# A change to a kernel

A Trainium2 kernel in Tile. Each change is traced through the code before it is run; then its result is given, and at the end why.

## The inputs

From the reference program:

~~~python
kernel_name = 'mk_decoder_preln_d1_seqx_r4_195fe3'
~~~

The reference program's inputs, by name, type and shape:

~~~text
x: float32 [16, 128, 1024]
ctx_4096: float32 [16, 128, 1024]
L0_attn_Wq: float32 [1024, 1024]
L0_attn_Wk: float32 [1024, 256]
L0_attn_Wv: float32 [1024, 256]
L0_attn_Wo: float32 [1024, 1024]
L0_ffn_W_res: float32 [16, 1024]
L0_ffn_W_pre: float32 [4, 1024]
L0_ffn_W_post: float32 [4, 1024]
L0_ffn_H_res_base: float32 [4, 4]
L0_ffn_H_pre_base: float32 [4]
L0_ffn_H_post_base: float32 [4]
L0_ffn_gate: float32 [1]
L0_ffn_W_branch: float32 [256, 256]
~~~

## The kernel

This version passes the check below.

~~~python
import heapq
import math
from contextlib import ExitStack
import numpy as np
import concourse.bass as bass
import concourse.tile as tile
from concourse import mybir
from concourse._compat import with_exitstack
FP = mybir.dt.float32
FR = mybir.dt.float32r
BF = mybir.dt.bfloat16
AF = mybir.ActivationFunctionType
ALU = mybir.AluOpType
AX = mybir.AxisListType
PSUM = bass.MemoryType.PSUM
DRAM = bass.MemoryType.DRAM
B, L, D = 16, 128, 1024
NK = D // 128
HD, NH, NKV = 32, 32, 8
TG = 4
W = TG * 128
NQKV = D + 2 * NKV * HD
ENDS = [7, 13, 16]
TOPK = 9
ITERS = 50
REFRESH = 7
TAU = 0.1
LN_EPS = 1e-5
RMS_EPS = 1.1920929e-07
PERIOD = 33
T_S, T_MX, T_M, T_ST, T_PT, T_SUM, T_DIV, T_OUT = 0, 3.29, 13.22, 1.0, 2.56, 54.8, 422239.83, 5.08
T_LN, T_X, T_DEL, T_TOP, T_WT, T_X2, T_DLD = 7.24, 5, 0, 9.35, 3.53, 2.3, 1.0
T_Z, T_ZT, T_LT, T_LOG, T_XP, T_XPT = 15, 2.82, 0.76, 8.03, 14.22, 1.18
SKS, MIXS = [45.0, 257.52, 400.81, 8, 8, 8], [11.22, 56.61, 24.78, 4, 4, 4]
NB = dict(mz=2, mx=1, hm=1, z=1, pt=4, xt=3, sv=2, s=2, P=2, qn=1, kept=2, corr=2, wT=2, ch=2, c=3, R=2)
HEAD = [[], [0], [1], [1, 0]]
SPEC = [[0, 0, 0, 0], [1, 1, 1, 1], [1, 1, 1, 1], [1, 1, 1, 1]]
BATCHES = 16
NF, SQ = 2, 0
XPA, YA = 0, 2
NEWT = 1
ACC, RSA = 1, 0
T_FILL, T_SPEC = 39.7, 24.48
REUSE, LNA = 'tile', 11
SKPS = [3, 0, 0, 0, 0, 0]
BIG = 3.0e38
NEG = -1.0e30
FIRST = ["ident", "cos", "sin", "f_c", "f_u"]
SECOND = ["mask", "f_k", "f_w", "g", "ge", "go", "sel"]
def constant_matrices():
    m = {}
    inv = (1.0 / np.float32(500000.0) ** (np.arange(0, HD, 2, dtype=np.float32) / np.float32(HD))).astype(np.float32)
    freqs = (np.arange(L, dtype=np.float32)[:, None] * inv[None]).astype(np.float32)
    m["cos"] = np.repeat(np.cos(freqs).T, 8, 0)
    m["sin"] = np.repeat(np.sin(freqs).T, 8, 0)
    p = np.arange(128)
    m["mask"] = np.where(p[None] > p[:, None], NEG, 0.0)
    m["ident"] = np.eye(128)
    t, f = np.arange(128)[:, None], np.arange(64)[None]
    sign = (-1.0) ** t
    even = 2 * np.pi * ((t * f) % 128) / 128
    odd = 2 * np.pi * ((t * (2 * f + 1)) % 256) / 256
    im = -np.sin(even)
    im[:, :1] = sign
    m["f_k"] = np.concatenate([np.cos(even), im], 1)
    m["f_c"] = m["f_k"].copy()
    m["f_c"][127, 0] += 128
    m["f_w"] = np.concatenate([np.cos(odd), -np.sin(odd)], 1)
    m["f_u"] = m["f_w"].copy()
    m["f_u"][127] -= m["f_w"].sum(0)
    g = np.concatenate([np.cos(even), -np.sin(even)], 1).T * 2 / 128
    g[0], g[64] = 0, sign[:, 0] / 128
    m["g"] = g
    ge = np.concatenate([np.cos(even), np.sin(even)], 1).T / 128
    ge[0], ge[64] = 1 / 256, sign[:, 0] / 256
    m["ge"] = ge
    m["go"] = np.concatenate([np.cos(odd), np.sin(odd)], 1).T / 128
    m["sel"] = (p[:, None] % 32 == p[None]) * 1.0
    return np.ascontiguousarray(np.stack([m[k] for k in FIRST + SECOND], 1).astype(np.float32))
def constant_tokens():
    return np.repeat(np.eye(32, dtype=np.float32), 4, 0)
@with_exitstack
def tile_decoder(ctx: ExitStack, tc, x, cx, wqkv, wo, wlog, base, gate, wb, mats, toks, zero, eye4, out):
    nc = tc.nc
    ACT, DVE, POOL, PE, SP = nc.scalar, nc.vector, nc.gpsimd, nc.tensor, nc.sync
    ACT.preload_act_table_set("natural_log_exp_and_others")
    SPQ = (SP, ACT)[SQ]
    cpool = ctx.enter_context(tc.tile_pool(name="const", bufs=1))
    small = ctx.enter_context(tc.tile_pool(name="small", bufs=3))
    dram = ctx.enter_context(tc.tile_pool(name="dram", bufs=1, space=DRAM))
    ident = cpool.tile([128, 128], FP, name="ident")
    qd = [dram.tile([TG, 2, 4, 2, 128, 128], FP, name=f"qd{g}") for g in range(B // TG)]
    kd = [dram.tile([TG, 2, 2, 128, 128], FP, name=f"kd{g}") for g in range(B // TG)]
    vd = [dram.tile([128, 256], FP, name=f"vd{b}") for b in range(B)]
    sd = dram.tile([B, 2, 2, 128, D], FP, name="sd")
    def rsqrt(v, eps):
        ve = small.tile([128, 1], FP, name="ve")
        DVE.tensor_scalar_add(ve, v, eps)
        r = small.tile([128, 1], FP, name="r")
        ACT.activation(r, ve, AF.Ln)
        r0 = small.tile([128, 1], FP, name="r0")
        ACT.activation(r0, r, AF.Exp, scale=-0.5)
        h = small.tile([128, 1], FP, name="h")
        DVE.tensor_scalar(h, r0, ve, r0, ALU.mult, ALU.mult)
        DVE.tensor_scalar(h, h, -0.5, 1.5, ALU.mult, ALU.add)
        r1 = small.tile([128, 1], FP, name="r1")
        DVE.tensor_scalar_mul(r1, r0, h)
        return r1
    def layernorm(o, i):
        st = small.tile([128, 2, 6], FP, name="st")
        for n in range(2):
            DVE.bn_stats(st[:, n, :], i[:, n * 512 : (n + 1) * 512])
        mv = small.tile([128, 2], FP, name="mv")
        DVE.bn_aggr(mv, st)
        r = rsqrt(mv[:, 1:2], LN_EPS)
        DVE.tensor_scalar(o, i, mv[:, 0:1], r, ALU.subtract, ALU.mult)
        return mv[:, 1:2], r
    def layernorm_act(o, i, sums, norm):
        mean = small.tile([128, 1], FP, name="mean")
        DVE.tensor_scalar(mean, sums[:, 0:1], sums[:, 1:2], -1.0 / D, ALU.add, ALU.mult)
        var = small.tile([128, 1], FP, name="var")
        ACT.activation(o, i, AF.Square, bias=mean, accum_out=var)
        DVE.tensor_scalar_mul(var, var, 1.0 / D)
        r = rsqrt(var, LN_EPS)
        if norm:
            DVE.tensor_scalar_mul(mean, mean, r)
            ACT.activation(o, i, AF.Identity, bias=mean, scale=r)
        else:
            DVE.tensor_scalar(o, i, mean, r, ALU.add, ALU.mult)
        return var, r
    def over(a, n):
        return a.unsqueeze(2).to_broadcast([128, a.shape[1], n])
    def repeat(a, n):
        return a.unsqueeze(1).to_broadcast([128, n, a.shape[1]])
    context = ExitStack()
    p2 = context.enter_context(tc.tile_pool(name="att2", bufs=2, side="right"))
    ps_f = ctx.enter_context(tc.tile_pool(name="ps_f", bufs=3, space=PSUM))
    with ExitStack() as att:
        xp = att.enter_context(tc.tile_pool(name="xs", bufs=2))
        wp = att.enter_context(tc.tile_pool(name="w", bufs=1))
        ps_mm = att.enter_context(tc.tile_pool(name="ps_mm", bufs=5, space=PSUM))
        am = p2.tile([128, len(FIRST) - 1, 128], FP, name="am", bufs=1)
        A = {k: am[:, i, :] for i, k in enumerate(FIRST[1:])}
        wh = wp.tile([128, NK, NQKV], FR, name="wh")
        wl = wp.tile([128, NK, NQKV], FR, name="wl")
        nc.scalar.dma_start(out=ident, in_=mats[:, 0, :])
        nc.scalar.dma_start(out=am, in_=mats[:, 1 : len(FIRST), :])
        def weights(j, n):
            k, c = slice(n * 4, n * 4 + 4), slice(j * 256, (j + 1) * 256)
            raw = p2.tile([128, 4, 256], FP, name="raw", padded_shape=[128, 4, 256])
            (SP, nc.scalar)[n].dma_start(out=raw, in_=wqkv[j, n])
            ACT.copy(wh[:, k, c], raw)
            (DVE, POOL)[n].tensor_sub(wl[:, k, c], raw, wh[:, k, c].bitcast(FP))
        def transposed(b, xh, xl):
            xt = p2.tile([128, D], FP, name="xt")
            SP.dma_start(out=xt, in_=x[b])
            layernorm(xt, xt)
            at = slice(b % TG * 128, (b % TG + 1) * 128)
            for h in range(2):
                tp = ps_f.tile([128, 4, 128], FP, name="ps")
                for k in range(4):
                    PE.transpose(tp[:, k, :], xt[:, (4 * h + k) * 128 : (4 * h + k + 1) * 128], ident)
                ACT.copy(xh[h][:, :, at], tp)
                DVE.tensor_sub(xl[h][:, :, at], tp, xh[h][:, :, at].bitcast(FP))
        def spectra(b):
            cb = p2.tile([128, D], FP, name="raw")
            SP.dma_start(out=cb, in_=cx[b])
            for i, m in enumerate(("f_c", "f_u")):
                re, im = sd[b, i, 0], sd[b, i, 1]
                F = p2.tile([128, D], FP, name="F", bufs=NF)
                for n in range(2):
                    cols = slice(n * 512, (n + 1) * 512)
                    ps = ps_f.tile([128, 512], FP, name="ps")
                    PE.matmul(ps, lhsT=A[m], rhs=cb[:, cols], start=True, stop=True)
                    ACT.copy(F[:, cols], ps)
                SPQ.dma_start(out=re[0:64, :], in_=F[0:64, :])
                o = 1 - i
                if o:
                    SPQ.dma_start(out=re[64:65, :], in_=F[64:65, :])
                SPQ.dma_start(out=re[64 + o : 128, :], in_=F[o:64, :])
                for h in range(2):
                    SPQ.dma_start(out=im[64 * h + o : 64 * h + 64, :], in_=F[64 + o : 128, :])
        four = lambda a: a.rearrange("p (t l) -> p t l", t=TG)
        def rotated(xh, xl, col, d):
            xs = []
            for u in range(2):
                ps = ps_mm.tile([128, W], FP, name="mm")
                c = slice(col + u * 128, col + (u + 1) * 128)
                for k in range(NK):
                    h, r = xh[k // 4][:, k % 4, :], xl[k // 4][:, k % 4, :]
                    PE.matmul(ps, lhsT=wh[:, k, c], rhs=h, start=k == 0, stop=False)
                    PE.matmul(ps, lhsT=wh[:, k, c], rhs=r, start=False, stop=False)
                    PE.matmul(ps, lhsT=wl[:, k, c], rhs=h, start=False, stop=k == NK - 1)
                xs.append(ps)
            co, si = repeat(A["cos"], TG), repeat(A["sin"], TG)
            for u in range(2):
                a = p2.tile([128, W], FP, name="ra")
                DVE.tensor_mul(four(a), four(xs[0]), (co, si)[u])
                b = p2.tile([128, W], FP, name="rb")
                DVE.tensor_mul(four(b), four(xs[1]), (si, co)[u])
                POOL.tensor_tensor(a, a, b, (ALU.subtract, ALU.add)[u])
                hi = p2.tile([128, W], FR, name="hi")
                ACT.copy(hi, a)
                lo = p2.tile([128, W], FR, name="lo")
                POOL.tensor_sub(lo, a, hi.bitcast(FP))
                for i, o in enumerate((hi, lo)):
                    SP.dma_start(out=d[:, i, u].rearrange("b c t -> c b t"), in_=four(o.bitcast(FP)))
        def values(g, xh, xl):
            for t in range(TG):
                ps = ps_mm.tile([128, 256], FP, name="mm", padded_shape=[128, W])
                at = slice(t * 128, (t + 1) * 128)
                for k in range(NK):
                    h, r = xh[k // 4][:, k % 4, at], xl[k // 4][:, k % 4, at]
                    vh, vl = wh[:, k, D + 256 :], wl[:, k, D + 256 :]
                    PE.matmul(ps, lhsT=h, rhs=vh, start=k == 0, stop=False)
                    PE.matmul(ps, lhsT=r, rhs=vh, start=False, stop=False)
                    PE.matmul(ps, lhsT=h, rhs=vl, start=False, stop=k == NK - 1)
                v = p2.tile([128, 256], FP, name="v", bufs=1)
                ACT.copy(v, ps)
                SP.dma_start(out=vd[g * TG + t], in_=v)
        def tokens(g):
            xh = [xp.tile([128, 4, W], FR, name=f"xh{h}") for h in range(2)]
            xl = [xp.tile([128, 4, W], FR, name=f"xl{h}") for h in range(2)]
            for t in range(TG):
                transposed(g * TG + t, xh, xl)
                yield xh, xl
        done = [0]
        def more_spectra(n):
            for _ in range(n):
                if done[0] < B:
                    spectra(done[0])
                    done[0] += 1
        blocks = iter([(j, n) for j in (4, 5, 0, 1, 2, 3) for n in range(2)])
        def more_weights(n):
            for _ in range(n):
                if (j := next(blocks, None)) is not None:
                    weights(*j)
        SP.dma_start(out=sd[:, 0, 1, 0:128:64, :], in_=zero)
        for t, ahead in enumerate(tokens(0)):
            for what in HEAD[t]:
                (more_weights if what else more_spectra)(1)
        for g in range(B // TG):
            xh, xl = ahead
            coming = iter(tokens(g + 1) if g + 1 < B // TG else ())
            more_weights(2)
            rotated(xh, xl, D, kd[g])
            more_weights(2)
            values(g, xh, xl)
            for p in range(4):
                more_weights(2)
                rotated(xh, xl, p * 256, qd[g][:, :, p])
                more_spectra(SPEC[g][p])
                ahead = next(coming, None)
    wp = ctx.enter_context(tc.tile_pool(name="wo", bufs=1, reuse_waits=REUSE))
    q1 = ctx.enter_context(tc.tile_pool(name="seq1", bufs=1, reuse_waits=REUSE))
    q2 = ctx.enter_context(tc.tile_pool(name="seq2", bufs=2, reuse_waits=REUSE))
    q3 = ctx.enter_context(tc.tile_pool(name="seq3", bufs=3, reuse_waits=REUSE))
    late = []
    def q_late():
        if not late:
            more_spectra(B)
            context.close()
            late.append(ctx.enter_context(tc.tile_pool(name="late", bufs=1, side="right", reuse_waits=REUSE)))
        return late[0]
    sk = ctx.enter_context(tc.tile_pool(name="sink", bufs=1, reuse_waits=REUSE))
    ps_sc = ctx.enter_context(tc.tile_pool(name="ps_sc", bufs=2, space=PSUM, reuse_waits=REUSE))
    ps_av = ctx.enter_context(tc.tile_pool(name="ps_av", bufs=1, space=PSUM, reuse_waits=REUSE))
    ps_o = ctx.enter_context(tc.tile_pool(name="ps_o", bufs=1, space=PSUM, reuse_waits=REUSE))
    bm = wp.tile([128, len(SECOND), 128], FP, name="bm")
    M = {k: bm[:, i, :] for i, k in enumerate(SECOND)}
    base_sb = wp.tile([128, 24], FP, name="base_sb")
    gate_sb = wp.tile([128, 1], FP, name="gate_sb")
    toks_sb = wp.tile([128, 32], FP, name="toks_sb")
    eye_sb = wp.tile([128, 16], FP, name="eye_sb")
    wlog_sb = wp.tile([128, NK, 32], FP, name="wlog_sb")
    wb_sb = wp.tile([128, 2, 256], FP, name="wb_sb")
    woh = wp.tile([128, NK, D], FR, name="woh")
    wol = wp.tile([128, NK, D], FR, name="wol")
    identb = wp.tile([128, 128], BF, name="identb")
    maskb = wp.tile([128, 128], BF, name="maskb")
    ones = wp.tile([128, 32], FP, name="ones")
    KS = [wp.tile([98, NKV * 128], FR, name=f"ks{i}") for i in range(2)]
    SP.dma_start(out=bm, in_=mats[:, len(FIRST) :, :])
    nc.scalar.dma_start(out=base_sb, in_=base.partition_broadcast(128))
    nc.scalar.dma_start(out=gate_sb, in_=gate.partition_broadcast(128))
    nc.scalar.dma_start(out=toks_sb, in_=toks)
    nc.scalar.dma_start(out=eye_sb, in_=eye4.partition_broadcast(128))
    nc.scalar.dma_start(out=wlog_sb, in_=wlog.rearrange("(k p) n -> p k n", p=128))
    nc.scalar.dma_start(out=wb_sb, in_=wb.rearrange("(k p) n -> p k n", p=128))
    DVE.tensor_copy(identb, ident)
    DVE.tensor_copy(maskb, M["mask"])
    POOL.memset(ones, 1.0)
    NINTH = [wp.tile([128, 4, 8], FP, name=f"ninth{i}") for i in range(3)]
    for i in range(3):
        POOL.memset(NINTH[i], -BIG)
    turn = [0]
    two = wp.tile([128, 1], FP, name="two")
    POOL.memset(two, 2.0)
    for i in range(2):
        POOL.memset(KS[i][96:98, :].bitcast(FP), 1.0)
    def weights_out(c):
        raw = q2.tile([128, D], FP, name="sv", bufs=NB["sv"], padded_shape=[128, D])
        SP.dma_start(out=raw, in_=wo[c * 128 : (c + 1) * 128, :])
        ACT.copy(woh[:, c, :], raw)
        (DVE, POOL)[c % 2].tensor_sub(wol[:, c, :], raw, woh[:, c, :].bitcast(FP))
    sg = wp.tile([128, 1], FP, name="sg")
    DVE.tensor_scalar(sg, gate_sb, -1.0, 87.0, ALU.mult, ALU.min)
    ACT.activation(sg, sg, AF.Exp)
    DVE.tensor_scalar_add(sg, sg, 1.0)
    sig = wp.tile([128, 1], FP, name="sig")
    DVE.reciprocal(sig, sg)
    rest = wp.tile([128, 1], FP, name="rest")
    DVE.tensor_scalar(rest, sig, -1.0, 1.0, ALU.mult, ALU.add)
    diag = wp.tile([128, 16], FP, name="diag")
    DVE.tensor_scalar_mul(diag, eye_sb, rest)
    scale = 1.0 / math.sqrt(HD)
    max_d = [[dram.tile([2, 16, 128], FP, name=f"mx{b}_{f}") for f in range(2)] for b in range(B)]
    def keys(b):
        g, t = divmod(b, TG)
        ks = KS[b % 2]
        rows = kd[g][t].rearrange("i u (d h) t -> i (u d) (h t)", h=8)
        for r, i in enumerate((0, 1, 0)):
            SP.dma_start(out=ks[32 * r : 32 * r + 32, :].bitcast(FP), in_=rows[i])
        return ks
    def queries(b, f):
        g, t = divmod(b, TG)
        qs = q2.tile([98, 2, 1024], FR, name="qs")
        rows = qd[g][t, :, 2 * f : 2 * f + 2].rearrange("i p u (d h) t -> i (u d) p (h t)", h=8)
        for r, i in enumerate((0, 0, 1)):
            SP.dma_start(out=qs[32 * r : 32 * r + 32].bitcast(FP), in_=rows[i])
        return qs.rearrange("r p c -> r (p c)")
    def maxima(b, ks, qs, f):
        mx = small.tile([128, 16], FP, name="mx")
        for s in range(4):
            g = 4 * f + s
            sc = ps_sc.tile([128, 4, 128], FP, name="sc")
            PE.matmul(sc, lhsT=identb, rhs=repeat(maskb, 4), start=True, stop=False)
            for j in range(4):
                h = 4 * s + j
                PE.matmul(
                    sc[:, j, :],
                    lhsT=qs[0:96, h * 128 : (h + 1) * 128],
                    rhs=ks[0:96, g * 128 : (g + 1) * 128],
                    start=False,
                    stop=j == 3,
                )
            DVE.tensor_reduce(mx[:, 4 * s : 4 * s + 4], sc, AX.X, ALU.max)
            yield T_S
        yield T_MX
        tp = ps_sc.tile([16, 128], FP, name="sc", padded_shape=[128, 512])
        PE.transpose(tp, mx, ident)
        nh = q2.tile([16, 128], FR, name="nh")
        ACT.activation(nh, tp, AF.Copy, scale=-1.0)
        nl = q2.tile([16, 128], FR, name="nl")
        DVE.scalar_tensor_tensor(nl, tp, -1.0, nh.bitcast(FP), ALU.mult, ALU.subtract)
        for i, o in enumerate((nh, nl)):
            SP.dma_start(out=max_d[b][f][i], in_=o.bitcast(FP))
        SP.dma_start(out=qs[96:98, :].bitcast(FP), in_=max_d[b][f].rearrange("i h t -> i (h t)"))
    def attended(b, ks, qs, v, f):
        pts = []
        for s in range(4):
            g = 4 * f + s
            st = ps_sc.tile([128, 512], FP, name="sc")
            PE.matmul(
                st, lhsT=ks[:, g * 128 : (g + 1) * 128], rhs=qs[:, s * 512 : (s + 1) * 512], start=True, stop=True
            )
            pt = q3.tile([128, 4, 128], FP, name="pt", bufs=NB["pt"])
            ACT.activation(pt.rearrange("p j t -> p (j t)"), st, AF.Exp, scale=scale)
            POOL.affine_select(
                pt, pt, pattern=[[0, 4], [1, 128]], compare_op=ALU.is_ge, fill=0.0, base=0, channel_multiplier=-1
            )
            pts.append(pt)
            yield T_ST
        yield T_PT
        sm = ps_av.tile([128, 512], FP, name="sm")
        for s, pt in enumerate(pts):
            PE.matmul(sm[32 * s : 32 * s + 32, :], lhsT=ones, rhs=pt, start=True, stop=True)
        av = ps_av.tile([128, 512], FP, name="av")
        for s, pt in enumerate(pts):
            n = (4 * f + s) * HD
            PE.matmul(av[32 * s : 32 * s + 32, :], lhsT=v[:, n : n + HD], rhs=pt, start=True, stop=True)
        R = q2.tile([128, 512], FP, name="R", bufs=NB["R"])
        ACT.activation(R, sm, AF.Ln)
        ACT.activation(R, R, AF.Exp, scale=-1.0)
        c = q2.tile([128, 512], FP, name="c", bufs=NB["c"])
        if NEWT == 0:
            DVE.tensor_mul(c, R, av)
        elif NEWT == 1:
            DVE.scalar_tensor_tensor(c, R, -1.0, sm, ALU.mult, ALU.mult)
            DVE.scalar_tensor_tensor(R, c, 2.0, R, ALU.add, ALU.mult)
            DVE.tensor_mul(c, R, av)
        elif NEWT == 3:
            e = q2.tile([128, 512], FP, name="e", bufs=1)
            DVE.tensor_mul(e, R, sm)
            DVE.tensor_mul(c, R, av)
            DVE.scalar_tensor_tensor(c, e, -2.0, c, ALU.add, ALU.mult)
        else:
            e = q2.tile([128, 512], FP, name="e", bufs=1)
            DVE.tensor_mul(e, R, sm)
            DVE.tensor_mul(c, R, av)
            if NEWT == 2:
                ACT.activation(e, e, AF.Identity, bias=two, scale=-1.0)
            else:
                POOL.tensor_scalar(e, e, -1.0, 2.0, ALU.mult, ALU.add)
            POOL.tensor_mul(c, c, e)
        ch = q2.tile([128, 512], FR, name="ch", bufs=NB["ch"])
        ACT.copy(ch, c)
        cl = q2.tile([128, 512], FR, name="cl", bufs=NB["ch"])
        POOL.tensor_sub(cl, c, ch.bitcast(FP))
        return ch, cl
    def added(xt, n, ps, sums, sign=1.0):
        o = xt[:, n * 512 : (n + 1) * 512]
        DVE.scalar_tensor_tensor(o, ps, sign, o, ALU.mult, ALU.add, accum_out=sums[:, n : n + 1])
    def projected_out(xt, cs, n, sums):
        cols = slice(n * 512, (n + 1) * 512)
        ps = ps_o.tile([128, 512], FP, name="o")
        for k in range(NK):
            h, r = (a[:, (k % 4) * 128 : (k % 4 + 1) * 128] for a in cs[k // 4])
            PE.matmul(ps, lhsT=h, rhs=woh[:, k, cols], start=k == 0, stop=False)
            PE.matmul(ps, lhsT=r, rhs=woh[:, k, cols], start=False, stop=False)
            PE.matmul(ps, lhsT=h, rhs=wol[:, k, cols], start=False, stop=k == NK - 1)
        added(xt, n, ps, sums, -1.0 if NEWT == 3 else 1.0)
    def cross(b, i, of, m, cols):
        ps = ps_f.tile([128, 512], FP, name="ps")
        PE.matmul(ps, lhsT=M[m], rhs=of, start=True, stop=True)
        v = q2.tile([128, 2, 512], FP, name="sv", bufs=NB["sv"], padded_shape=[128, 2, 512])
        SP.dma_start(out=v, in_=sd[b, i, :, :, cols].rearrange("r p c -> p r c"))
        s = q_late().tile([128, 512], FP, name="s", bufs=NB["s"])
        ACT.copy(s[0:64, :], ps[64:128, :])
        ACT.activation(s[64:128, :], ps[0:64, :], AF.Copy, scale=-1.0)
        P = q_late().tile([128, 512], FP, name="P", bufs=NB["P"])
        DVE.tensor_mul(P, v[:, 0, :], ps)
        POOL.tensor_mul(s, s, v[:, 1, :])
        POOL.tensor_add(P, P, s)
        return P
    def delays(b, qn, cols):
        P = cross(b, 0, qn[:, cols], "f_k", cols)
        yield T_X
        cps = ps_f.tile([128, 4, 128], FP, name="ps")
        for i in range(4):
            PE.matmul(cps[:, i, :], lhsT=P[:, i * 128 : (i + 1) * 128], rhs=M["g"], start=True, stop=True)
        corr = q2.tile([128, 4, 128], FP, name="corr", bufs=NB["corr"])
        ACT.copy(corr, cps)
        top = small.tile([128, 4, 8], FP, name="top")
        kept = q2.tile([128, 4, 128], FP, name="kept", bufs=NB["kept"])
        for i in range(4):
            DVE.max(top[:, i, :], corr[:, i, :])
            DVE.match_replace(kept[:, i, :], top[:, i, :], corr[:, i, :], -BIG)
        ninth = NINTH[turn[0] % len(NINTH)]
        turn[0] += 1
        DVE.tensor_reduce(ninth[:, :, 0], kept, AX.X, ALU.max)
        neg = small.tile([128, 4], FP, name="neg")
        POOL.tensor_scalar_mul(neg, top[:, :, 0], -1.0)
        ex = small.tile([128, 4, TOPK], FP, name="ex")
        DVE.tensor_sub(ex[:, :, 0:8], top, top[:, :, 0:1].to_broadcast([128, 4, 8]))
        DVE.tensor_sub(ex[:, :, 8], ninth[:, :, 0], top[:, :, 0])
        ACT.activation(ex, ex, AF.Exp)
        rs = small.tile([128, 4], FP, name="rs")
        DVE.tensor_reduce(rs, ex, AX.X, ALU.add)
        DVE.reciprocal(rs, rs)
        for i in range(4):
            DVE.match_replace(kept[:, i, :], ninth[:, i, :], kept[:, i, :], -BIG)
            ACT.activation(corr[:, i, :], corr[:, i, :], AF.Exp, bias=neg[:, i : i + 1])
            if RSA:
                ACT.activation(corr[:, i, :], corr[:, i, :], AF.Copy, scale=rs[:, i : i + 1])
        if not RSA:
            POOL.tensor_mul(corr, corr, over(rs, 128))
        DVE.scalar_tensor_tensor(kept, kept, -BIG, corr, ALU.is_equal, ALU.mult)
        return kept
    def delayed(b, xt, cols, kept, sums):
        tp = ps_f.tile([128, 4, 128], FP, name="ps")
        for i in range(4):
            PE.transpose(tp[:, i, :], kept[:, i, :], ident)
        wT = q_late().tile([128, 512], FP, name="wT", bufs=NB["wT"])
        ACT.copy(wT, tp.rearrange("p i l -> p (i l)"))
        yield T_WT
        pe = cross(b, 0, wT, "f_k", cols)
        yield T_X2
        po = cross(b, 1, wT, "f_w", cols)
        yield T_X
        o = ps_f.tile([128, 512], FP, name="ps")
        PE.matmul(o, lhsT=M["ge"], rhs=pe, start=True, stop=False)
        PE.matmul(o, lhsT=M["go"], rhs=po, start=False, stop=True)
        added(xt, cols.start // 512, o, sums)
    xd = [dram.tile([128, D], FP, name=f"xd{b}") for b in range(B)]
    zd = [dram.tile([128, D], FP, name=f"zd{b}") for b in range(B)]
    hd = [dram.tile([128, 4, 4], FP, name=f"hd{b}") for b in range(B)]
    def logits(b, xt, lg, sums):
        if YA == 2:
            SP.dma_start(out=out[b], in_=xt)
        z = q_late().tile([128, D], FP, name="z", bufs=NB["z"])
        var, r = layernorm_act(z, xt, sums, LNA & 8) if LNA & 2 else layernorm(z, xt)
        SP.dma_start(out=zd[b], in_=z)
        ms = small.tile([128, 1], FP, name="ms")
        DVE.tensor_scalar(ms, r, var, r, ALU.mult, ALU.mult)
        r = rsqrt(ms, RMS_EPS)
        yield T_Z
        zT = q_late().tile([128, NK, 128], FP, name="zT")
        for h in range(2):
            tp = ps_f.tile([128, 4, 128], FP, name="ps")
            for k in range(4):
                PE.transpose(tp[:, k, :], z[:, (4 * h + k) * 128 : (4 * h + k + 1) * 128], ident)
            ACT.copy(zT[:, 4 * h : 4 * h + 4, :], tp)
        yield T_ZT
        ps = ps_f.tile([128, 128], FP, name="ps", padded_shape=[128, 512])
        for k in range(NK):
            s = slice(32 * (k % 4), 32 * (k % 4) + 32)
            PE.matmul(ps[s, :], lhsT=wlog_sb[:, k, :], rhs=zT[:, k, :], start=k < 4, stop=k >= 4)
        lT = q1.tile([128, 128], FP, name="lT")
        ACT.copy(lT, ps)
        yield T_LT
        ps = ps_f.tile([128, 24], FP, name="ps", padded_shape=[128, 512])
        PE.matmul(ps, lhsT=lT, rhs=M["sel"][:, 0:24], start=True, stop=True)
        DVE.scalar_tensor_tensor(lg, ps, r, base_sb, ALU.mult, ALU.add)
        return z
    def branch(b, xt, z, lg):
        hp = small.tile([128, 2, 4], FP, name="hp")
        l4 = lg[:, 16:24].rearrange("p (k n) -> p k n", k=2)
        mx = small.tile([128, 2], FP, name="mx2")
        DVE.tensor_reduce(mx, l4, AX.X, ALU.max)
        DVE.tensor_sub(hp, l4, mx.unsqueeze(2).to_broadcast([128, 2, 4]))
        ACT.activation(hp, hp, AF.Exp)
        DVE.tensor_reduce(mx, hp, AX.X, ALU.add)
        rx = small.tile([128, 2], FP, name="rx")
        DVE.reciprocal(rx, mx)
        DVE.tensor_mul(hp, hp, rx.unsqueeze(2).to_broadcast([128, 2, 4]))
        xp = q_late().tile([128, 256], FP, name="xp")
        if XPA:
            xs = q_late().tile([128, 2, 256], FP, name="xs")
            ACT.activation(xp, z[:, 0:256], AF.Copy, scale=hp[:, 0, 0:1])
            for n in range(1, 4):
                o = xs[:, n % 2, :]
                ACT.activation(o, z[:, n * 256 : (n + 1) * 256], AF.Copy, scale=hp[:, 0, n : n + 1])
                POOL.tensor_add(xp, xp, o)
        else:
            DVE.tensor_scalar_mul(xp, z[:, 0:256], hp[:, 0, 0:1])
            for n in range(1, 4):
                DVE.scalar_tensor_tensor(xp, z[:, n * 256 : (n + 1) * 256], hp[:, 0, n : n + 1], xp, ALU.mult, ALU.add)
        yield T_XP
        tp = ps_f.tile([128, 2, 128], FP, name="ps", padded_shape=[128, 4, 128])
        for k in range(2):
            PE.transpose(tp[:, k, :], xp[:, k * 128 : (k + 1) * 128], ident)
        xpT = q_late().tile([128, 2, 128], FP, name="xpT")
        ACT.copy(xpT, tp)
        yield T_XPT
        ps = ps_f.tile([128, 256], FP, name="ps", padded_shape=[128, 512])
        for k in range(2):
            PE.matmul(ps, lhsT=xpT[:, k, :], rhs=wb_sb[:, k, :], start=k == 0, stop=k == 1)
        if YA:
            ys = q_late().tile([128, 4, 256], FP, name="mx", bufs=NB["mx"])
            for i in range(4):
                ACT.activation(ys[:, i, :], ps, AF.Copy, scale=hp[:, 1, i : i + 1])
            if YA == 2:
                POOL.dma_start(out=out[b], in_=ys.rearrange("p i c -> p (i c)"), accum_op=ALU.add)
                return
            POOL.tensor_add(xt, xt, ys.rearrange("p i c -> p (i c)"))
        else:
            for i in range(4):
                o = xt[:, i * 256 : (i + 1) * 256]
                DVE.scalar_tensor_tensor(o, ps, hp[:, 1, i : i + 1], o, ALU.mult, ALU.add)
        SP.dma_start(out=out[b] if ACC else xd[b], in_=xt)
    def sinkhorn(Z, n, gi):
        flat = lambda a: a.rearrange("p t i j -> p (t i) j")
        turned = lambda a: a.rearrange("p t i j -> p t j i")
        of_cols = lambda a: a.unsqueeze(2).to_broadcast([128, n, 4, 4])
        uv = sk.tile([128, 2, n, 4], FP, name=f"uv{gi % 2}")
        un, vn = uv[:, 0], uv[:, 1]
        P = sk.tile([128, n, 4, 4], FP, name=f"P{gi % 2}")
        for rows in (True, False):
            m = sk.tile([128, n, 4], FP, name=f"m{gi % 2}")
            m_over = over(m.rearrange("p t i -> p (t i)"), 4)
            l = sk.tile([128, n, 4], FP, name=f"l{gi % 2}")
            if rows:
                DVE.tensor_reduce(m, Z, AX.X, ALU.max)
                DVE.tensor_sub(flat(P), flat(Z), m_over)
            else:
                DVE.tensor_sub(flat(P), flat(Z), over(un.rearrange("p t i -> p (t i)"), 4))
                DVE.tensor_reduce(m, turned(P), AX.X, ALU.max)
                DVE.tensor_sub(P, P, of_cols(m))
            ACT.activation(P, P, AF.Exp)
            DVE.tensor_reduce(l, P if rows else turned(P), AX.X, ALU.add)
            ACT.activation(l, l, AF.Ln)
            DVE.tensor_add(un if rows else vn, m, l)
        assert (ITERS - 1) % REFRESH == 0
        for block in range((ITERS - 1) // REFRESH):
            DVE.tensor_sub(flat(P), flat(Z), over(un.rearrange("p t i -> p (t i)"), 4))
            DVE.tensor_sub(P, P, of_cols(vn))
            ACT.activation(P, P, AF.Exp)
            prod = sk.tile([128, 2, n, 4], FP, name=f"prod{gi % 2}", bufs=2)
            for it in range(REFRESH):
                s = sk.tile([128, 2, n, 4], FP, name=f"s{gi % 2}", bufs=2)
                r = sk.tile([128, 2, n, 4], FP, name=f"r{gi % 2}", bufs=2)
                DVE.tensor_reduce(s[:, 0], P, AX.X, ALU.add)
                DVE.reciprocal(r[:, 0], s[:, 0])
                (POOL if SKPS[gi] & 1 else DVE).tensor_mul(flat(P), flat(P), over(r[:, 0].rearrange("p t i -> p (t i)"), 4))
                DVE.tensor_reduce(s[:, 1], turned(P), AX.X, ALU.add)
                DVE.reciprocal(r[:, 1], s[:, 1])
                (POOL if SKPS[gi] & 2 else DVE).tensor_mul(P, P, of_cols(r[:, 1]))
                if it == 0:
                    POOL.tensor_copy(prod, s)
                else:
                    POOL.tensor_mul(prod, prod, s)
            if block < (ITERS - 1) // REFRESH - 1:
                ACT.activation(prod, prod, AF.Ln)
                DVE.tensor_add(uv, uv, prod)
            yield SKS[gi]
        return P
    def mixed(bs, lg):
        n, gi = len(bs), ENDS.index(bs[-1] + 1)
        Z = sk.tile([128, n, 4, 4], FP, name=f"Z{gi % 2}")
        DVE.tensor_scalar_mul(Z.rearrange("p t i j -> p t (i j)"), lg[:, :, 0:16], 1.0 / TAU)
        H = (yield from sinkhorn(Z, n, gi)).rearrange("p t i j -> p t (i j)")
        DVE.scalar_tensor_tensor(H, H, sig, repeat(diag, n), ALU.mult, ALU.add)
        HT = sk.tile([128, n, 4, 4], FP, name=f"HT{gi % 2}")
        POOL.tensor_copy(HT, H.rearrange("p t (i j) -> p t j i", i=4))
        for t, b in enumerate(bs):
            SP.dma_start(out=hd[b], in_=HT[:, t])
        yield 4
        for t, b in enumerate(bs):
            hs = small.tile([128, 4, 4], FP, name="hs")
            SP.dma_start(out=hs, in_=hd[b].rearrange("(k t) j i -> (t j) k i", k=4))
            z = q_late().tile([128, 4, 256], FP, name="mz", bufs=NB["mz"])
            SP.dma_start(out=z, in_=zd[b].rearrange("(k t) (j c) -> (t j) k c", k=4, j=4))
            xt = q_late().tile([128, 4, 256], FP, name="mx", bufs=NB["mx"])
            if not ACC:
                SP.dma_start(out=xt, in_=xd[b].rearrange("(k t) (j c) -> (t j) k c", k=4, j=4))
            hm = q_late().tile([128, 4, 32, 4], FP, name="hm", bufs=NB["hm"])
            POOL.tensor_mul(
                hm,
                hs.unsqueeze(2).to_broadcast([128, 4, 32, 4]),
                toks_sb.unsqueeze(1).unsqueeze(3).to_broadcast([128, 4, 32, 4]),
            )
            for h in range(2):
                ps = ps_f.tile([128, 2, 256], FP, name="ps")
                for k in range(2):
                    PE.matmul(
                        ps[:, k, :],
                        lhsT=hm[:, 2 * h + k].rearrange("p t i -> p (t i)"),
                        rhs=z[:, 2 * h + k, :],
                        start=True,
                        stop=True,
                    )
                if ACC:
                    ACT.copy(xt[:, 2 * h : 2 * h + 2, :], ps)
                else:
                    DVE.tensor_add(xt[:, 2 * h : 2 * h + 2, :], xt[:, 2 * h : 2 * h + 2, :], ps)
            o = out[b].rearrange("(k t) (j c) -> (t j) k c", k=4, j=4)
            if ACC:
                POOL.dma_start(out=o, in_=xt, accum_op=ALU.add)
            else:
                SP.dma_start(out=o, in_=xt)
            yield MIXS[gi]
    groups = [list(range(a, e)) for a, e in zip([0, *ENDS], ENDS)]
    cols = [slice(0, 512), slice(512, 1024)]
    lgs = {}
    def batch(b):
        if b == 0:
            for c in range(NK):
                weights_out(c)
        ks = keys(b)
        QS = []
        for f in range(2):
            QS.append(queries(b, f))
            yield from maxima(b, ks, QS[f], f)
        v = q2.tile([128, 256], FP, name="v")
        SP.dma_start(out=v, in_=vd[b])
        yield T_M
        cs = []
        for f in range(2):
            cs.append((yield from attended(b, ks, QS[f], v, f)))
        yield T_SUM
        xt = q_late().tile([128, D], FP, name="xt", bufs=NB["xt"])
        SP.dma_start(out=xt, in_=x[b])
        sums = small.tile([128, 2], FP, name="sums", bufs=8)
        for n in range(2):
            projected_out(xt, cs, n, sums)
            yield T_OUT
        qn = q_late().tile([128, D], FP, name="qn", bufs=NB["qn"])
        layernorm_act(qn, xt, sums, LNA & 4) if LNA & 1 else layernorm(qn, xt)
        yield T_LN
        kept = []
        for c in cols:
            kept.append((yield from delays(b, qn, c)))
            yield T_DEL
        yield T_TOP
        sums = small.tile([128, 2], FP, name="sums", bufs=8)
        for c, k in zip(cols, kept):
            yield from delayed(b, xt, c, k, sums)
        yield T_DLD
        bs = next(bs for bs in groups if b in bs)
        if b == bs[0]:
            lgs[bs[0]] = sk.tile([128, len(bs), 24], FP, name="lg", bufs=2)
        lg = lgs[bs[0]][:, b - bs[0], :]
        z = yield from logits(b, xt, lg, sums)
        yield T_LOG
        yield from branch(b, xt, z, lg)
        if b == bs[-1]:
            yield 0.0
            yield from mixed(bs, lgs[bs[0]])
    def fill():
        while done[0] < B and not late:
            more_spectra(1)
            yield T_SPEC
    flows = [(b * PERIOD, b, batch(b)) for b in range(BATCHES)] + [(T_FILL, B, fill())]
    heapq.heapify(flows)
    while flows:
        t, b, flow = heapq.heappop(flows)
        if (wait := next(flow, None)) is not None:
            heapq.heappush(flows, (t + wait, b, flow))
    if not late:
        more_spectra(B)
        context.close()
_OUT = ((B, L, D), np.float32)
def kernel(**inputs):
    import concourse.bacc as bacc
    from concourse.bass_utils import run_bass_kernel_spmd
    a = {k: np.asarray(v) for k, v in inputs.items()}
    wq = a["L0_attn_Wq"].reshape(D, 4, 8, 2, HD // 2).transpose(0, 1, 3, 4, 2).reshape(D, D)
    wk = a["L0_attn_Wk"].reshape(D, 8, 2, HD // 2).transpose(0, 2, 3, 1).reshape(D, 256)
    wo = a["L0_attn_Wo"].reshape(2, 4, 4, HD, D).transpose(0, 2, 1, 3, 4).reshape(D, D)
    wlog = np.concatenate([a["L0_ffn_W_res"], a["L0_ffn_W_pre"], a["L0_ffn_W_post"], np.zeros((8, D), np.float32)]).T
    base = np.concatenate(
        [a["L0_ffn_H_res_base"].reshape(-1), a["L0_ffn_H_pre_base"], a["L0_ffn_H_post_base"]]
    )
    given = {
        "x": a["x"],
        "cx": a["ctx_4096"],
        "wqkv": np.concatenate([wq, wk, a["L0_attn_Wv"]], 1).reshape(2, 4, 128, 6, 256).transpose(3, 0, 2, 1, 4),
        "wo": wo,
        "wlog": wlog,
        "base": base,
        "gate": a["L0_ffn_gate"],
        "wb": a["L0_ffn_W_branch"],
        "mats": constant_matrices(),
        "toks": constant_tokens(),
        "zero": np.zeros((B, 2, D), np.float32),
        "eye4": np.eye(4, dtype=np.float32).reshape(16),
    }
    nc = bacc.Bacc("TRN2", target_bir_lowering=False, num_devices=1)
    arrays, args = {}, []
    for name, v in given.items():
        v = np.ascontiguousarray(v)
        arrays[f"in_{name}"] = v
        args.append(nc.dram_tensor(f"in_{name}", v.shape, mybir.dt.from_np(v.dtype), kind="ExternalInput").ap())
    shape, dtype = _OUT
    args.append(nc.dram_tensor("out_0", shape, mybir.dt.from_np(np.dtype(dtype)), kind="ExternalOutput").ap())
    with tile.TileContext(nc, schedule_with_timeline_sim=True) as tc:
        tile_decoder(tc, *args)
    r = run_bass_kernel_spmd(nc, [arrays], core_ids=[0])
    return r.results[0]["out_0"]
~~~

## The check

Each version is built for the chip and then run in the instruction-level simulator with its race detector on. The run must end, and the outputs must be finite and agree with the reference within bounds. A version can fail by a data race, a semaphore race, a deadlock, NaN or inf, wrong values, a read of memory that it has not written, or a refusal by the build. The simulator fills memory that was never written with NaN and refuses most reads of bytes that still belong to an earlier tile. Tile gives a tile its slot at its first write; tiles of one tag take their slots in the order in which the code first writes them, while other ready work may be reordered; a deadlock over slots is found when the kernel is built.

## Change 1, to the kernel above

~~~diff
--- before.py
+++ after.py
@@ -28,17 +28,16 @@
 LN_EPS = 1e-5
 RMS_EPS = 1.1920929e-07
 PERIOD = 33
-T_S, T_MX, T_M, T_ST, T_PT, T_SUM, T_DIV, T_OUT = 0, 3.29, 13.22, 1.0, 2.56, 54.8, 422239.83, 5.08
+T_S, T_MX, T_M, T_ST, T_PT, T_SUM, T_DIV, T_OUT = 0, 3.29, 13.22, 1.0, 2.56, 46.8, 8.0, 5.08
 T_LN, T_X, T_DEL, T_TOP, T_WT, T_X2, T_DLD = 7.24, 5, 0, 9.35, 3.53, 2.3, 1.0
 T_Z, T_ZT, T_LT, T_LOG, T_XP, T_XPT = 15, 2.82, 0.76, 8.03, 14.22, 1.18
 SKS, MIXS = [45.0, 257.52, 400.81, 8, 8, 8], [11.22, 56.61, 24.78, 4, 4, 4]
-NB = dict(mz=2, mx=1, hm=1, z=1, pt=4, xt=3, sv=2, s=2, P=2, qn=1, kept=2, corr=2, wT=2, ch=2, c=3, R=2)
+NB = dict(mz=2, mx=1, hm=1, z=1, pt=4, xt=3, sv=2, s=2, P=2, qn=1, kept=2, corr=2, wT=2, ch=2, c=2, R=2)
 HEAD = [[], [0], [1], [1, 0]]
 SPEC = [[0, 0, 0, 0], [1, 1, 1, 1], [1, 1, 1, 1], [1, 1, 1, 1]]
 BATCHES = 16
 NF, SQ = 2, 0
 XPA, YA = 0, 2
-NEWT = 1
 ACC, RSA = 1, 0
 T_FILL, T_SPEC = 39.7, 24.48
 REUSE, LNA = 'tile', 11
@@ -101,10 +100,10 @@
         r0 = small.tile([128, 1], FP, name="r0")
         ACT.activation(r0, r, AF.Exp, scale=-0.5)
         h = small.tile([128, 1], FP, name="h")
-        DVE.tensor_scalar(h, r0, ve, r0, ALU.mult, ALU.mult)
+        DVE.scalar_tensor_tensor(h, r0, ve, r0, ALU.mult, ALU.mult)
         DVE.tensor_scalar(h, h, -0.5, 1.5, ALU.mult, ALU.add)
         r1 = small.tile([128, 1], FP, name="r1")
-        DVE.tensor_scalar_mul(r1, r0, h)
+        DVE.tensor_mul(r1, r0, h)
         return r1
     def layernorm(o, i):
         st = small.tile([128, 2, 6], FP, name="st")
@@ -123,7 +122,7 @@
         DVE.tensor_scalar_mul(var, var, 1.0 / D)
         r = rsqrt(var, LN_EPS)
         if norm:
-            DVE.tensor_scalar_mul(mean, mean, r)
+            DVE.tensor_mul(mean, mean, r)
             ACT.activation(o, i, AF.Identity, bias=mean, scale=r)
         else:
             DVE.tensor_scalar(o, i, mean, r, ALU.add, ALU.mult)
@@ -294,8 +293,6 @@
     for i in range(3):
         POOL.memset(NINTH[i], -BIG)
     turn = [0]
-    two = wp.tile([128, 1], FP, name="two")
-    POOL.memset(two, 2.0)
     for i in range(2):
         POOL.memset(KS[i][96:98, :].bitcast(FP), 1.0)
     def weights_out(c):
@@ -314,6 +311,9 @@
     diag = wp.tile([128, 16], FP, name="diag")
     DVE.tensor_scalar_mul(diag, eye_sb, rest)
     scale = 1.0 / math.sqrt(HD)
+    sum_d, inv_d = (
+        [[dram.tile([4, 512], FP, name=f"{k}{b}_{f}") for f in range(2)] for b in range(B)] for k in ("sum", "inv")
+    )
     max_d = [[dram.tile([2, 16, 128], FP, name=f"mx{b}_{f}") for f in range(2)] for b in range(B)]
     def keys(b):
         g, t = divmod(b, TG)
@@ -375,42 +375,32 @@
         sm = ps_av.tile([128, 512], FP, name="sm")
         for s, pt in enumerate(pts):
             PE.matmul(sm[32 * s : 32 * s + 32, :], lhsT=ones, rhs=pt, start=True, stop=True)
+        sums = q2.tile([128, 512], FP, name="sums", bufs=1)
+        ACT.copy(sums, sm)
+        SP.dma_start(out=sum_d[b][f], in_=sums[0:128:32, :])
+        few = small.tile([128, 16], FP, name="few")
+        SP.dma_start(out=few, in_=sum_d[b][f].rearrange("s (p c) -> (s p) c", c=16))
         av = ps_av.tile([128, 512], FP, name="av")
         for s, pt in enumerate(pts):
             n = (4 * f + s) * HD
             PE.matmul(av[32 * s : 32 * s + 32, :], lhsT=v[:, n : n + HD], rhs=pt, start=True, stop=True)
+        inv = small.tile([128, 16], FP, name="inv")
+        DVE.reciprocal(inv, few)
+        SP.dma_start(out=inv_d[b][f].rearrange("s (p c) -> (s p) c", c=16), in_=inv)
         R = q2.tile([128, 512], FP, name="R", bufs=NB["R"])
-        ACT.activation(R, sm, AF.Ln)
-        ACT.activation(R, R, AF.Exp, scale=-1.0)
+        for s in range(4):
+            SP.dma_start(out=R[32 * s : 32 * s + 32, :], in_=inv_d[b][f][s].partition_broadcast(32))
+        yield T_DIV
         c = q2.tile([128, 512], FP, name="c", bufs=NB["c"])
-        if NEWT == 0:
-            DVE.tensor_mul(c, R, av)
-        elif NEWT == 1:
-            DVE.scalar_tensor_tensor(c, R, -1.0, sm, ALU.mult, ALU.mult)
-            DVE.scalar_tensor_tensor(R, c, 2.0, R, ALU.add, ALU.mult)
-            DVE.tensor_mul(c, R, av)
-        elif NEWT == 3:
-            e = q2.tile([128, 512], FP, name="e", bufs=1)
-            DVE.tensor_mul(e, R, sm)
-            DVE.tensor_mul(c, R, av)
-            DVE.scalar_tensor_tensor(c, e, -2.0, c, ALU.add, ALU.mult)
-        else:
-            e = q2.tile([128, 512], FP, name="e", bufs=1)
-            DVE.tensor_mul(e, R, sm)
-            DVE.tensor_mul(c, R, av)
-            if NEWT == 2:
-                ACT.activation(e, e, AF.Identity, bias=two, scale=-1.0)
-            else:
-                POOL.tensor_scalar(e, e, -1.0, 2.0, ALU.mult, ALU.add)
-            POOL.tensor_mul(c, c, e)
+        DVE.tensor_mul(c, R, av)
         ch = q2.tile([128, 512], FR, name="ch", bufs=NB["ch"])
         ACT.copy(ch, c)
         cl = q2.tile([128, 512], FR, name="cl", bufs=NB["ch"])
         POOL.tensor_sub(cl, c, ch.bitcast(FP))
         return ch, cl
-    def added(xt, n, ps, sums, sign=1.0):
+    def added(xt, n, ps, sums):
         o = xt[:, n * 512 : (n + 1) * 512]
-        DVE.scalar_tensor_tensor(o, ps, sign, o, ALU.mult, ALU.add, accum_out=sums[:, n : n + 1])
+        DVE.scalar_tensor_tensor(o, ps, 1.0, o, ALU.mult, ALU.add, accum_out=sums[:, n : n + 1])
     def projected_out(xt, cs, n, sums):
         cols = slice(n * 512, (n + 1) * 512)
         ps = ps_o.tile([128, 512], FP, name="o")
@@ -419,7 +409,7 @@
             PE.matmul(ps, lhsT=h, rhs=woh[:, k, cols], start=k == 0, stop=False)
             PE.matmul(ps, lhsT=r, rhs=woh[:, k, cols], start=False, stop=False)
             PE.matmul(ps, lhsT=h, rhs=wol[:, k, cols], start=False, stop=k == NK - 1)
-        added(xt, n, ps, sums, -1.0 if NEWT == 3 else 1.0)
+        added(xt, n, ps, sums)
     def cross(b, i, of, m, cols):
         ps = ps_f.tile([128, 512], FP, name="ps")
         PE.matmul(ps, lhsT=M[m], rhs=of, start=True, stop=True)
@@ -492,7 +482,7 @@
         var, r = layernorm_act(z, xt, sums, LNA & 8) if LNA & 2 else layernorm(z, xt)
         SP.dma_start(out=zd[b], in_=z)
         ms = small.tile([128, 1], FP, name="ms")
-        DVE.tensor_scalar(ms, r, var, r, ALU.mult, ALU.mult)
+        DVE.scalar_tensor_tensor(ms, r, var, r, ALU.mult, ALU.mult)
         r = rsqrt(ms, RMS_EPS)
         yield T_Z
         zT = q_late().tile([128, NK, 128], FP, name="zT")
~~~

### Trace

**Step 1. The diff, hunk by hunk.**
- Constants: `T_SUM` 54.8 to 46.8, `T_DIV` 422239.83 to 8.0, `NB["c"]` 3 to 2, `NEWT` gone. The T values are virtual times that order the flows in the heap.
- `rsqrt`: two `[128,1]` instructions change form.
- `layernorm_act`: the `mean` product becomes `tensor_mul`.
- `two` and its memset go.
- New DRAM tiles `sum_d`, `inv_d`, each `[4, 512]` per (b, f).
- `attended`: new tile `sums` (q2, 1 buffer), `few` and `inv` (small, 3 buffers); DMAs through `sum_d` and `inv_d`; R filled by four broadcasts; `yield T_DIV`; one `tensor_mul` for c.
- `added` and `projected_out`: the sign argument goes.
- `logits`: the `ms` instruction changes form.

**Step 2. The `[128,1]` rewrites.** `DVE.scalar_tensor_tensor(h, r0, ve, r0, ALU.mult, ALU.mult)` is (r0·ve)·r0, the value of the old two-scalar form. `ms` is r·var·r in the same way. All operands are FP32 in SBUF and start at partition 0, so both SBUF inputs share a quadrant. `DVE.tensor_mul(mean, mean, r)` writes in place with equal shapes. Values are unchanged.

**Step 3. Names removed.** Does anything still use `two` or `NEWT`? The uses were in `attended` and in the call to `added`, and both are rewritten. With NEWT at 1 the sign was 1.0, which the new constant keeps.

**Step 4. The new arithmetic.** `ones` is `[128, 32]`, so rows 32s to 32s+31 of `sm` all hold the sums of group s. `sums[0:128:32, :]` picks rows 0, 32, 64 and 96, giving `[4, 512]`, the shape of `sum_d[b][f]`. The view `"s (p c) -> (s p) c"` with c=16 has p=32, giving `[128, 16]`, which matches `few`. `inv` goes back through the same view. `inv_d[b][f][s]` is 512 long and its broadcast fills 32 rows of R. Every byte of R is written, by four DMAs covering 128 rows.
The generator that builds `sum_d, inv_d` yields twice and unpacks into two lists, with names such as `sum0_0` and `inv0_0`. The DRAM round trips pass through Tile tiles, so the writes and reads are tracked. The causal mask keeps the diagonal, so a sum is not zero by masking.

**Step 5. Legality.** DVE takes R from SBUF and av from PSUM, one PSUM input. ACT reads `sm` and DMA reads `sums` in SBUF, so no DMA touches PSUM. The partition step of 32 is in dim 0 of a DMA operand; the Trainium skill puts the exact one-row rule on compute engines and warns DMA only of later dims.

**Step 6. Space.** q2 loses one `c` (2 KiB) and gains `sums` (2 KiB). `few` and `inv` are 64 bytes times 3 each. Growth is small and the pool total cannot be fully formed here.

**Step 7. Flow times, because `yield T_DIV` moves code order.** Flow b starts at 33b. For b=0:
- t=0: `queries(0,0)` and the four `sc` of `maxima` f=0 (T_S is 0), then `yield T_MX`.
- t=3.29: transpose, `queries(0,1)`, the four `sc` of f=1.
- t=6.58: transpose, `v`, `yield T_M`.
- t=19.80, 20.80, 21.80, 22.80: `st` of f=0, s=0..3. t=23.80: T_PT. t=26.36: sm, av, R, `yield T_DIV`.
- t=34.36: c, ch, cl; then f=1 begins: `st` s=0 at 34.36, s=1 at 35.36, s=2 at 36.36, s=3 at 37.36.
- t=40.92: sm, av of f=1. t=48.92: c. t=95.72: projections.

Flow 1 on the same scale: t=33 `queries(1,0)` and four `sc`; t=36.29 transpose, `queries(1,1)` and four `sc` of f=1, with zero waits between them; t=39.58 on.

**Step 8. Do av, sm, R and c overlap between flows?** Flow 0 holds av of f=1 until 48.92, and flow 1 first writes sm at 59.36. They do not cross in code order. `xt` lives from 95.72 to about 155, under three periods, so its three buffers suffice. ch of flow 1 is coded at 67.36, before the projections of flow 0 at 95.72; those need only ch, cl, xt, the `sums` of `small`, weights and the `o` bank, none of which stands behind the later ch, so the projections can go first.

**Step 9. Does `qs` overlap?** The tag has two buffers: `qs = q2.tile([98, 2, 1024], FR, name="qs")`. Order of first writes: qs(0,0), qs(0,1), qs(1,0), qs(1,1). qs(1,0) at t=33 takes the slot of qs(0,0), last read by `st` at 22.80. qs(1,1), coded at 36.29, needs a slot while qs(0,1) still has readers at 36.36 and 37.36: `st` s=2 and s=3 with `rhs=qs[:, s * 512 : (s + 1) * 512]`. qs(1,0) is live until attended of flow 1 at 52.80. So qs(1,1) waits for those two `st` matmuls. That alone would clear by reordering, if the matmuls can run.

**Step 10. Can `st` s=2 of flow 0 run first?** It is `st = ps_sc.tile([128, 512], FP, name="sc")`, the same tag as the `sc` of `maxima` and the transpose, in a pool with `bufs=2`. Code order of first writes in that tag:
- st(0,1,0) at 34.36, st(0,1,1) at 35.36;
- at 36.29: tp(1,0), sc(1,1,0), sc(1,1,1), sc(1,1,2), sc(1,1,3);
- st(0,1,2) at 36.36, st(0,1,3) at 37.36.

Tiles of one tag are first written in code order, so st(0,1,2) comes after sc(1,1,0..3). sc(1,1,0) has as first write the `identb` matmul, which needs no qs and takes a slot; its next matmuls use `lhsT=qs[0:96, h * 128 : (h + 1) * 128]` of qs(1,1), and only after them can `tensor_reduce` free it. sc(1,1,1) takes the second slot likewise. Neither can be freed.

The cycle: qs(1,1) waits for st(0,1,2) and st(0,1,3) to release qs(0,1); those wait for `sc` slots behind sc(1,1,0..3); these wait for qs(1,1).

**Step 11. Was the cycle there before the change?** Without `T_DIV`, f=1 of flow 0 has its `st` at 26.36 to 29.36, all before flow 1 starts at 33. The order was clean. The gap of 36.29 against 36.36 is narrow, yet s=3 at 37.36 is beyond it too, and the times are fixed numbers that repeat every period.

**Step 12. Weighing.** Arithmetic, shapes and operands close in steps 2 to 5. The cycle of step 10 follows from fixed heap times and the tag order, so it holds on every schedule that keeps that order, and it is met when the kernel is built. A refusal for space is the lesser possibility. The forecast is a deadlock over the `qs` and `sc` slots, first at flows 0 and 1.

Verdict before the run: it deadlocks (chance of passing: 8 in 100).

### Result

The version deadlocked.

~~~text
DeadlockException: Deadlock detected!
Tile v_3668 (needed by I-3669, InstDMACopy from kernel.py::656) is waiting for a slot of tag 'v' (without tag= or offset=, a tile's tag is its name) of pool 'seq2' (bufs=2); all of that tag's slots are held by v_3273, v_3431.
Tile qs_3379 (needed by I-3380, InstDMACopy from kernel.py::330) is waiting for a slot of tag 'qs' (without tag= or offset=, a tile's tag is its name) of pool 'seq2' (bufs=2); all of that tag's slots are held by qs_3231, qs_3321.
Tile sv_4266 (needed by I-4267, InstDMACopy from kernel.py::417) is waiting for a slot of tag 'sv' (without tag= or offset=, a tile's tag is its name) of pool 'seq2' (bufs=2); all of that tag's slots are held by sv_3959, sv_4013.
Tile xt_5058 (needed by I-5059, InstDMACopy from kernel.py::663) is waiting for a slot of tag 'xt' (without tag= or offset=, a tile's tag is its name) of pool 'late' (bufs=3); all of that tag's slots are held by xt_3746, xt_4102, xt_4560.
Tile sc_3398 (needed by I-3399, InstMatmult from kernel.py::337) is waiting for a slot of tag 'sc' (without tag= or offset=, a tile's tag is its name) of pool 'ps_sc' (bufs=2); all of that tag's slots are held by sc_3384, sc_3391.
Tile o_3822 (needed by I-3823, InstMatmult from kernel.py::409) is waiting for a slot of tag 'o' (without tag= or offset=, a tile's tag is its name) of pool 'ps_o' (bufs=1); all of that tag's slots are held by o_3749.
If the tiles on a line above must be live at the same time, raise bufs= for their tag or give some of them another tag.
  line 737, in kernel: with tile.TileContext(nc, schedule_with_timeline_sim=True) as tc:
~~~

## Trying a fix

Step 10 found this cycle: `qs_3379` waits while `qs_3231` and `qs_3321` hold both slots, and `sc_3398` waits behind `sc_3384` and `sc_3391`. `T_DIV` at 8.0 codes the last `st` matmuls too late; it must stay below 3.64 to precede flow 1.

~~~diff
--- before.py
+++ after.py
@@ -29,5 +29,5 @@
 RMS_EPS = 1.1920929e-07
 PERIOD = 33
-T_S, T_MX, T_M, T_ST, T_PT, T_SUM, T_DIV, T_OUT = 0, 3.29, 13.22, 1.0, 2.56, 46.8, 8.0, 5.08
+T_S, T_MX, T_M, T_ST, T_PT, T_SUM, T_DIV, T_OUT = 0, 3.29, 13.22, 1.0, 2.56, 48.8, 3.0, 5.08
 T_LN, T_X, T_DEL, T_TOP, T_WT, T_X2, T_DLD = 7.24, 5, 0, 9.35, 3.53, 2.3, 1.0
 T_Z, T_ZT, T_LT, T_LOG, T_XP, T_XPT = 15, 2.82, 0.76, 8.03, 14.22, 1.18
~~~

The `st` tiles of f=1 now fall at 29.36 to 32.36, before flow 1 starts at 33, so `qs` and `sc` regain their passing order. Two waits of 3.0 plus 48.8 make 54.8, which returns the projections to 87.72. Two `c` buffers hold flow 1's pair until those projections free `ch`. The DRAM round trip and the space total remain unproven, a modest risk. Chance of passing: 88 in 100.

The patched version passed the check.

The run confirms that the patched timings remove the deadlock and that the build fits; the patched version was not run on a chip. It cures the fault for the check and keeps the DRAM round trip. It gives up part of the pause, `T_DIV` from 8.0 to 3.0, with `T_SUM` raised to 48.8; no run tested that second number alone. A third `qs` buffer would take 8 KiB more per partition, which the open pools do not leave free.

## Why change 1 failed

The deciding rule, from the check's text, is that tiles of one tag are first written in code order. Heap times fix that order, and `T_DIV` inside `attended` also delays the f=1 half, so its last `st` tiles are coded behind tiles that need the `qs` slot they would free. Before the change these lines were protected because both halves followed without that pause, and all `st` tiles preceded flow 1.

On a chip. The build stops while the instructions are being ordered, so no program exists and nothing reaches a chip.

The trace in hindsight. Step 10 decided it, on the times of step 7, which recount correctly. The ids agree: qs_3321 to qs_3379 is 58, which is 42 for flow 1's own tiles and instructions plus 16 for flow 0's c, ch, cl and two `st` trips; qs_3379 to v_3431 is 52 against 42 from qs_3231 to v_3273, the extra 10 being the third and fourth `st` trips.

Step 9 is false in "live until attended of flow 1 at 52.80": that is the first `st` of f=0; the fourth reads qs(1,0) at 55.80. The cycle is unaffected.

Step 6 left the space total open; the build stopped in ordering, and the patched version fits. No second fault showed.

To carry over. When a change adds a virtual-time yield inside one of several interleaved flows, recompute the code times of every later tile in that flow. Then check, for each tag shared with the next flow, whether a tile that would free a slot is now coded after tiles that need that slot.
